# A change to a kernel

A Trainium2 kernel in raw Bass. Each change is traced through the code before it is run; then its result is given, and at the end why.

## The inputs

From the reference program:

~~~python
kernel_name = 'mk_decoder_postln_d1_seqx_r8_d5aff5'
~~~

The reference program's inputs, by name, type and shape:

~~~text
x: float32 [64, 64, 256]
ctx_2048: float32 [64, 64, 256]
mask_1xSxS2_ff0: float32 [1, 64, 64]
L0_attn_qkv: float32 [256, 768]
L0_attn_o_proj: float32 [256, 256]
L0_attn_gamma: float32 [256]
L0_attn_beta: float32 [256]
L0_xattn_Wq: float32 [256, 2048]
L0_xattn_bq: float32 [2048]
L0_xattn_Wk: float32 [256, 512]
L0_xattn_bk: float32 [512]
L0_xattn_Wv: float32 [256, 512]
L0_xattn_bv: float32 [512]
L0_xattn_Wo: float32 [2048, 256]
L0_xattn_qn_w: float32 [128]
L0_xattn_kn_w: float32 [128]
L0_ffn_gate_w: float32 [64, 256]
L0_ffn_gu_w: float32 [64, 128, 256]
L0_ffn_dp_w: float32 [64, 256, 64]
L0_ffn_sh_gate_w: float32 [64, 256]
L0_ffn_sh_up_w: float32 [64, 256]
L0_ffn_sh_down_w: float32 [256, 64]
L0_ffn_sh_gate1_w: float32 [1, 256]
~~~

## The kernel

This version passes the check below. Parts that the changes do not touch are left out, as marked.

~~~python
from collections import namedtuple
from contextlib import ExitStack
import concourse.bass as bass
from concourse import mybir
F32 = mybir.dt.float32
F32R = mybir.dt.float32r
BF16 = mybir.dt.bfloat16
I32 = mybir.dt.int32
U32 = mybir.dt.uint32
ALU = mybir.AluOpType
ACT = mybir.ActivationFunctionType
AX = mybir.AxisListType
P = 128
B, S, D = 64, 64, 256
# ... lines 15 to 20 left out
EXPERTS, INNER, TOP_K = 64, 64, 8
# ... lines 22 to 24 left out
XW = 272
SLOT8, TOK, GATE = D, D + TOP_K, D + TOP_K + 1
# ... lines 27 to 50 left out
def decoder(nc, x, ctx, mask, qkv, o_proj, gamma, beta, wq, bq, wk, bk, wv, bv, wo, qn_w, kn_w, router, gate_up,
# ... lines 52 to 67 left out
    xrow = [kept.enter_context(nc.sbuf_tensor(f"xrow{n}", [P, XW], F32)) for n in range(2)]
    with ExitStack() as place:
        dp = place.enter_context(nc.sbuf_tensor("dp", [P, DP_W], F32))
        gu = place.enter_context(nc.sbuf_tensor("gu", [P, GU_W], F32))
        places = place.enter_context(nc.sbuf_tensor("places", [1, 2 * TILE_ROWS], I32))
        rows = place.enter_context(nc.sbuf_tensor("rows", [1, 2 * TILE_ROWS], I32))
        slot_of = place.enter_context(nc.sbuf_tensor("slot_of", [P, 3, 2 * SPARSE_STEPS], F32))
    attention = {name: nc.alloc_semaphore(name) for name in ATTENTION_SIGNALS}
    attention_phase(nc, attention, x, ctx, mask, qkv, o_proj, gamma, beta, wq, bq, wk, bk, wv, bv, wo, qn_w, kn_w,
                    router, x1_d, slot_d, row_d, meta_d, place_d, first_d, bound_d, count, jump, gate_up, down, gu, dp,
                    places, rows, slot_of, weights, scattered, xrow)
# ... lines 79 to 85 left out
Tile = namedtuple("Tile", "n slot uses")
def wait_alone(eng, signal, count, held):
    eng.wait_ge(signal, count)
    eng.sem_inc(held)
# ... lines 90 to 100 left out
qt_copied scored cross_masked cross_max cross_shifted cross_exp cross_sum cross_recip cross_probs cross_pt
cross_pt_copied cross_out ot_hi ot_lo cross_proj h2_done h2_stats h2_moments h2_var h2_rstd x2_normed x2_transposed
x2t_copied routed logits_copied top8 top_removed top_mask top_bias route_exp shared_exp route_kept route_sum
shared_plus route_recip shared_gate route_w
pool_held rows_cleared slots_cleared pages_cleared rows_numbered order_made tables_made
mid_step beyond_found beyond_moved moved
counted_up found row_found depth tables_out
token_named ranked placed counted slots_kept slots_sorted meta_stored row_stored0 row_stored1
""".split()
def attention_phase(nc, sig, x, ctx, mask, qkv, o_proj, gamma, beta, wq, bq, wk, bk, wv, bv, wo, qn_w, kn_w, router,
                    x1_d, slot_d, row_d, meta_d, place_d, first_d, bound_d, count, jump, gate_up, down, gu, dp,
                    places, rows, slot_of, weights, scattered, xrow):
    with ExitStack() as stack:
        def sb(name, shape, dt=F32):
            return stack.enter_context(nc.sbuf_tensor(name, shape, dt))
# ... lines 116 to 139 left out
        with nc.sbuf_tensor("wo_stage", [P, HEADS * D], F32) as wo_stage:
# ... lines 141 to 197 left out
        before = sb("before", [P, P], BF16)
# ... lines 199 to 211 left out
        meta = sb("meta", [P, 2 * EXPERTS])
# ... lines 213 to 215 left out
        sh_e = sb("sh_e", [P, 1])
        sh_p = sb("sh_p", [P, 1])
        def bank(name, n):
            return stack.enter_context(nc.psum_tensor(name, [P, n, 512], F32))
# ... lines 220 to 225 left out
        def at(tile, stage, *which):
            if tile is not None:
                stage(tile.n, *which)
        def at_slot(tile, stage, *which):
            if tile is not None:
                stage(tile, *which)
# ... lines 232 to 260 left out
        def _(sp):
# ... lines 262 to 277 left out
            def store_row(tile):
                t, slot, uses = tile
                wait_alone(sp, sig["x2_normed"], t + 1, sig["sp_held"])
                wait_alone(sp, sig["token_named"], t + 1, sig["sp_held"])
                wait_alone(sp, sig["shared_gate"], t + 1, sig["sp_held"])
                sp.wait_ge(sig["slots_sorted"], t + 1)
                sp.dma_start(row_d[bass.ts(t, P), :], xrow[slot][:, :])\
                    .then_inc(sig[f"row_stored{slot}"], 16)
            def store_meta(t):
                wait_alone(sp, sig["slots_kept"], t + 1, sig["sp_held"])
                sp.wait_ge(sig["route_w"], t + 1)
                sp.dma_start(meta_d[bass.ts(t, P), :], meta[:, :]).then_inc(sig["meta_stored"], 16)
# ... lines 290 to 332 left out
            def step(a, b, c, d, e, f):
# ... lines 334 to 347 left out
                at_slot(e, store_row)
# ... lines 349 to 377 left out
            sp.wait_ge(sig["meta_stored"], 16 * TILES)
            for slot in range(2):
                sp.wait_ge(sig[f"row_stored{slot}"], 16 * (TILES // 2))
        @block.gpsimd
        def _(pool):
            nc.gpsimd.memset(minus_half[:, :], -0.5).then_inc(sig["constants"], 1)
            for slot in range(2):
                nc.gpsimd.memset(xrow[slot][:, :], 0.0).then_inc(sig["rows_cleared"], 1)
# ... lines 386 to 397 left out
            for slot in range(2):
                nc.gpsimd.iota(xrow[slot][:, TOK:TOK + 1], [[0, 1]], base=COLS * P * (slot - 2), channel_multiplier=COLS,
                               allow_small_or_imprecise_dtypes=True).then_inc(sig["rows_numbered"], 1)
            nc.gpsimd.iota(which[:, :], [[1, 3]], base=0, channel_multiplier=3,
                           allow_small_or_imprecise_dtypes=True).then_inc(sig["tables_made"], 1)
            pool.wait_ge(sig["order_made"], 1)
            nc.gpsimd.affine_select(out=p1t[:, :], in_=p1t[:, :], compare_op=ALU.is_ge, fill=0.0,
                                    base=-1, pattern=[[1, P]], channel_multiplier=-1).then_inc(sig["order_made"], 1)
            pool.wait_ge(sig["order_made"], 2)
            nc.gpsimd.tensor_copy(before[:, :], p1t[:, :]).then_inc(sig["tables_made"], 1)
            nc.gpsimd.memset(identity[:, :], 0.0).then_inc(sig["identity_zeroed"], 1)
            nc.gpsimd.memset(causal[:, :], 0.0).then_inc(sig["causal_zeroed"], 1)
            pool.wait_ge(sig["identity_zeroed"], 1)
            nc.gpsimd.affine_select(out=identity[:, :], in_=identity[:, :], compare_op=ALU.not_equal, fill=1.0,
                                    base=0, pattern=[[-1, P]], channel_multiplier=1).then_inc(sig["identity_made"], 1)
            pool.wait_ge(sig["causal_zeroed"], 1)
            nc.gpsimd.affine_select(out=causal[:, :], in_=causal[:, :], compare_op=ALU.is_ge, fill=MASKED,
                                    base=0, pattern=[[-1, P]], channel_multiplier=1).then_inc(sig["causal_half"], 1)
            pool.wait_ge(sig["causal_half"], 1)
            nc.gpsimd.affine_select(out=causal[:, 0:S], in_=causal[:, 0:S], compare_op=ALU.is_ge, fill=MASKED,
                                    base=S - 1, pattern=[[0, S]], channel_multiplier=-1)\
                .then_inc(sig["causal_made"], 1)
            pool.wait_ge(sig["constants"], 1)
            pool.wait_ge(sig["norm_loaded"], 32)
            def ahead(i):
                if i == 1:
                    pool.wait_ge(sig["wkv_hi"], 1)
                    nc.gpsimd.tensor_tensor(flat(wkv_w[LO][:, :, :]), kv_stage,
                                            flat(wkv_w[HI][:, :, :]).bitcast(F32), ALU.subtract)\
                        .then_inc(sig["wkv_lo"], 1)
            def power(done, out_, base, width, start, n1):
                pool.wait_ge(sig[start], n1)
                nc.gpsimd.tensor_tensor(out_, base, minus_half[:, 0:width], ALU.pow).then_inc(sig[done], 1)
            def power_x(t):
                power("x_rstd", x_rs[:, :], x_ve[:, :], 1, "x_var", t + 1)
            def power_h1(t):
                power("h1_rstd", h1_rs[:, :], h1_ve[:, :], 1, "h1_var", t + 1)
            def power_h2(t):
                power("h2_rstd", h2_rs[:, :], h2_ve[:, :], 1, "h2_var", t + 1)
            def scale_x(t):
                pool.wait_ge(sig["x_hat"], t + 1)
                nc.gpsimd.tensor_tensor(x_g[:, :], x_hat[:, :], gamma_b[:, :], ALU.mult).then_inc(sig["x_scaled"], 1)
                pool.wait_ge(sig["x_scaled"], t + 1)
                nc.gpsimd.tensor_tensor(x_n[:, :], x_g[:, :], beta_b[:, :], ALU.add).then_inc(sig["x_normed"], 1)
            def power_queries(t, n):
                heads = slice(n * half, (n + 1) * half)
                power("q_rstd", q2_rs[:, heads], q2_ve[:, heads], half, "q_var", 2 * t + n + 1)
            def power_keys(t):
                power("k_rstd", k2_rs[:, :], k2_ve[:, :], KV, "k_var", t + 1)
            def scale_queries(t):
                pool.wait_ge(sig["q_rstd"], 2 * t + 2)
                nc.gpsimd.tensor_tensor(q2s[:, half:, :], q2[:, half:, :],
                                        q2_rs[:, half:].unsqueeze(2).to_broadcast([P, half, HD]),
                                        ALU.mult).then_inc(sig["q_normed_b"], 1)
            def scale_keys(t):
                pool.wait_ge(sig["k_rstd"], t + 1)
                nc.gpsimd.tensor_tensor(k2s[:, :, :], k2[:, :, :], k2_rs[:, :].unsqueeze(2).to_broadcast([P, KV, HD]),
                                        ALU.mult).then_inc(sig["k_normed"], 1)
            def bias_values(t):
                if isinstance(t, int) and t == 0:
                    pool.wait_ge(sig["small_loaded"], 16 * SMALL)
                pool.wait_ge(sig["v2_copied"], t + 1)
                pool.wait_ge(sig["cross_out"], 2 * t)
                nc.gpsimd.tensor_tensor(flat(v2[:, :, :]), v2_new[:, :], bkv_b[:, KW:2 * KW], ALU.add)\
                    .then_inc(sig["v2_biased"], 1)
            def scatter(tile, k):
                t, slot, uses = tile
                if k == 0:
                    if isinstance(t, int) and t == 0:
                        pool.wait_ge(sig["slots_cleared"], 16 * (EXPERTS // 8))
                    for name in ("x2_normed", "token_named", "shared_gate", "slots_sorted"):
                        wait_alone(pool, sig[name], t + 1, sig["pool_held"])
                nc.gpsimd.indirect_dma_start(
                    out=slot_d[:, :],
                    out_offset=bass.IndirectOffsetOnAxis(ap=xrow[slot][:, SLOT8 + k:SLOT8 + k + 1].bitcast(U32), axis=0),
                    in_=xrow[slot][:, :], in_offset=None, bounds_check=SLOT_ROWS - 1, oob_is_err=False)\
                    .then_inc(scattered[slot], 16)
            def step(a, b, c, d, e, f):
                at(d, power_keys)
                at(d, scale_keys)
                at(d, scale_queries)
# ... lines 479 to 498 stand in the diff
                wait_alone(pool, sig["q_biased"], 4 * t + 1, sig["pool_held"])
            def far_pages_ready():
                pool.wait_ge(sig["pages_cleared"], 16 * FAR_STEPS)
            pipeline(pool, step, ahead=ahead, middle=far_pages_ready)
        @block.tensor
        def _(pe):
            def transpose_in(target, source):
                for c in range(C):
                    last = nc.tensor.transpose(target[:, c * P:(c + 1) * P], source[:, c * P:(c + 1) * P],
                                               identity[:, :])
                return last
            def product(target, left, right):
                for n, (a, b) in enumerate(PASSES):
                    for c in range(C):
                        last = nc.tensor.matmul(target, left[a][:, c, :], right(b, c), start=(n == 0 and c == 0),
                                                stop=(n == len(PASSES) - 1 and c == C - 1))
                return last
            def x_transpose(t):
                pe.wait_ge(sig["x_normed"], t + 1)
                pe.wait_ge(sig["qkt_copied"], t)
                transpose_in(bank_a[:, 0, :], x_n).then_inc(sig["xn_transposed"], 1)
            def self_project(t):
                if isinstance(t, int) and t == 0:
                    pe.wait_ge(sig["qkv_lo"], 1)
                pe.wait_ge(sig["xn_lo"], t + 1)
                product(bank_a[:, 1, :], xnt, lambda b, c: qkv_w[b][:, c, 0:2 * D]).then_inc(sig["qk_projected"], 1)
                product(bank_a[:, 0, 0:D], xnt, lambda b, c: qkv_w[b][:, c, 2 * D:3 * D])\
                    .then_inc(sig["v_projected"], 1)
            def self_transpose(t):
                pe.wait_ge(sig["qk_copied"], t + 1)
                pe.wait_ge(sig["v_copied"], t + 1)
                for c in range(2 * C):
                    last = nc.tensor.transpose(bank_a[:, 0, c * P:(c + 1) * P], qk[:, c * P:(c + 1) * P],
                                               identity[:, :])
                last.then_inc(sig["qk_transposed"], 1)
            def self_score(t):
                pe.wait_ge(sig["qkt_copied"], t + 1)
                for c in range(C):
                    last = nc.tensor.matmul(bank_a[:, 1, 0:P], qkt[:, c, :], qkt[:, C + c, :], start=(c == 0),
                                            stop=(c == C - 1))
                last.then_inc(sig["self_scored"], 1)
            def self_probs_transpose(t):
                pe.wait_ge(sig["self_probs"], t + 1)
                pe.wait_ge(sig["x1_lo"], t)
                nc.tensor.transpose(bank_b[:, 0, 0:P], p1n[:, :], identity[:, :]).then_inc(sig["self_pt"], 1)
            def self_attend(t):
                pe.wait_ge(sig["self_pt_copied"], t + 1)
                for c in range(C):
                    last = nc.tensor.matmul(bank_b[:, 0, c * P:(c + 1) * P], v[:, c * P:(c + 1) * P], p1t[:, :],
                                            start=True, stop=True)
                last.then_inc(sig["self_out"], 1)
            def self_output(t):
                if isinstance(t, int) and t == 0:
                    pe.wait_ge(sig["small_loaded"], 16 * SMALL)
                pe.wait_ge(sig["self_ot"], t + 1)
                for c in range(C):
                    last = nc.tensor.matmul(bank_b[:, 0, 0:D], o1t[:, c, :], o_w[:, c, :], start=(c == 0),
                                            stop=(c == C - 1))
                last.then_inc(sig["self_proj"], 1)
            def x1_transpose(t):
                pe.wait_ge(sig["x1_normed"], t + 1)
                transpose_in(bank_b[:, 0, :], x1).then_inc(sig["x1_transposed"], 1)
            def query_project(t, g):
                if isinstance(t, int) and t == 0 and g == 0:
                    pe.wait_ge(sig["wq_lo"], 1)
                if g == 0:
                    pe.wait_ge(sig["x1_lo"], t + 1)
                if g < 2:
                    pe.wait_ge(sig["cross_masked"], 2 * t)
                elif g == 2:
                    pe.wait_ge(sig["kt_copied"], t)
                    if not (isinstance(t, int) and t < 3):
                        pe.wait_ge(sig["counted"], t - 2)
                else:
                    pe.wait_ge(sig["q_biased"], 4 * t + 1)
                product(turns[g % 3], x1t, lambda b, c: wq_w[b][:, c, g * 512:(g + 1) * 512])\
                    .then_inc(sig["q_projected"], 1)
            def key_project(t):
                if isinstance(t, int) and t == 0:
                    pe.wait_ge(sig["wkv_lo"], 1)
# ... lines 579 to 642 left out
            def x2_transpose(tile):
                t, slot, uses = tile
# ... lines 645 to 647 left out
                transpose_in(bank_r, xrow[slot]).then_inc(sig["x2_transposed"], 1)
# ... lines 649 to 662 left out
            def step(a, b, c, d, e, f):
                at(c, self_attend)
                at(d, query_transpose, 0)
                at_slot(f, x2_transpose)
# ... lines 667 to 691 left out
        def _(act):
# ... lines 693 to 759 left out
            def route_exp(t):
# ... lines 761 to 763 left out
                nc.scalar.activation(sh_e[:, :], logits[:, EXPERTS:EXPERTS + 1], ACT.Exp, scale=-1.0)\
                    .then_inc(sig["shared_exp"], 1)
# ... lines 766 to 801 left out
        def _(dve):
# ... lines 803 to 805 left out
            def moments(source, stat, mv, ve, name, n1):
                nc.vector.bn_stats(stat[:, :], source[:, :]).then_inc(sig[name + "_stats"], 1)
                wait_alone(dve, sig[name + "_stats"], n1, sig["dve_held"])
                nc.vector.bn_aggr(mv[:, :], stat[:, :]).then_inc(sig[name + "_moments"], 1)
                dve.wait_ge(sig[name + "_moments"], n1)
                nc.vector.tensor_scalar_add(ve[:, :], mv[:, 1:2], LN_EPS).then_inc(sig[name + "_var"], 1)
            def normalise(done, target, source, mv, rs, name, n1):
                dve.wait_ge(sig[name + "_rstd"], n1)
# ... lines 814 to 832 left out
            def self_normalise(t):
                dve.wait_ge(sig["self_exp"], t + 1)
                nc.vector.reciprocal(p1_rec[:, :], p1_sum[:, :]).then_inc(sig["self_recip"], 1)
# ... lines 836 to 850 left out
                low("x1_lo", flat(x1t[LO][:, :, :]), bank_b[:, 0, 0:D], flat(x1t[HI][:, :, :]), "x1_hi", t + 1)
            def ctx_low(t):
                low("ctx_lo", flat(ctxt[LO][:, :, :]), flat(ctx_in[:, :, :]), flat(ctxt[HI][:, :, :]), "ctx_hi", t + 1)
            def bias_keys(t):
                dve.wait_ge(sig["k_projected"], t + 1)
                nc.vector.tensor_tensor(flat(k2[:, :, :]), turns[1], bkv_b[:, 0:KW], ALU.add)\
                    .then_inc(sig["k_biased"], 1)
            def mean_square(ss, ve, name, count):
                dve.wait_ge(sig[name + "_sumsq"], count)
                nc.vector.tensor_scalar(ve, ss, 1.0 / HD, RMS_EPS, ALU.mult, ALU.add)\
                    .then_inc(sig[name + "_var"], 1)
            def key_square(t):
                mean_square(k2_ss[:, :], k2_ve[:, :], "k", t + 1)
                if isinstance(t, int) and t == 0:
                    low("wo_lo", flat(wo_w[LO][:, :, :]), wo_stage[:, :], flat(wo_w[HI][:, :, :]), "wo_hi", 1)
            def query_bias(t, g):
                dve.wait_ge(sig["q_projected"], 4 * t + g + 1)
                nc.vector.tensor_tensor(q_work[:, g * 512:(g + 1) * 512], turns[g % 3],
                                        bq_b[:, g * 512:(g + 1) * 512], ALU.add).then_inc(sig["q_biased"], 1)
            def query_square(t, n):
                heads = slice(n * half, (n + 1) * half)
                mean_square(q2_ss[:, heads], q2_ve[:, heads], "q", 4 * t + 2 * n + 2)
            def query_norm(t):
                dve.wait_ge(sig["q_rstd"], 2 * t + 1)
                nc.vector.tensor_tensor(q2s[:, 0:half, :], q2[:, 0:half, :],
                                        q2_rs[:, 0:half].unsqueeze(2).to_broadcast([P, half, HD]), ALU.mult)\
                    .then_inc(sig["q_normed_a"], 1)
            def cross_mask(t, n):
                dve.wait_ge(sig["scored"], 2 * t + n + 1)
                nc.vector.tensor_tensor(s2[:, :, n, :], bank_c[:, n, :].rearrange("p (a e) -> p a e", e=S),
                                        mask_t[:, :].unsqueeze(1).to_broadcast([P, PAIRS, S]), ALU.add)\
                    .then_inc(sig["cross_masked"], 1)
            rows = s2[:, :, :, :].rearrange("p a b c -> p (a b) c")
            def cross_max(t):
                dve.wait_ge(sig["cross_masked"], 2 * t + 2)
                nc.vector.reduce_max(s2_max[:, :], rows, AX.X).then_inc(sig["cross_max"], 1)
            def cross_shift(t):
                dve.wait_ge(sig["cross_max"], t + 1)
                nc.vector.tensor_tensor(rows, rows, s2_max[:, :].unsqueeze(2).to_broadcast([P, HEADS, S]),
                                        ALU.subtract).then_inc(sig["cross_shifted"], 1)
            def cross_sum(t):
                dve.wait_ge(sig["cross_exp"], t + 1)
                nc.vector.tensor_reduce(s2_sum[:, :], rows, AX.X, ALU.add).then_inc(sig["cross_sum"], 1)
                dve.wait_ge(sig["cross_sum"], t + 1)
                nc.vector.reciprocal(s2_rec[:, :], s2_sum[:, :]).then_inc(sig["cross_recip"], 1)
            def cross_normalise(t):
                dve.wait_ge(sig["cross_recip"], t + 1)
                nc.vector.tensor_tensor(rows, rows, s2_rec[:, :].unsqueeze(2).to_broadcast([P, HEADS, S]),
                                        ALU.mult).then_inc(sig["cross_probs"], 1)
            def cross_out_low(t, m):
                for n in range(2):
                    low("ot_lo", o2t[LO][:, m * half:(m + 1) * half, n * S:(n + 1) * S],
                        bank_d[:, n, :].rearrange("p (h s) -> p h s", s=S),
                        o2t[HI][:, m * half:(m + 1) * half, n * S:(n + 1) * S], "ot_hi", 4 * t + 2 * m + n + 1)
            def x2_add(t):
                dve.wait_ge(sig["cross_proj"], t + 1)
                dve.wait_ge(sig["x1_res_loaded"], 16 * t + 16)
                nc.vector.tensor_tensor(h2[:, :], x1_res[:, :], bank_d[:, 0, 0:D], ALU.add).then_inc(sig["h2_done"], 1)
                dve.wait_ge(sig["h2_done"], t + 1)
                moments(h2, h2_stat, h2_mv, h2_ve, "h2", t + 1)
            def x2_norm(tile):
                t, slot, uses = tile
                if isinstance(t, int) and t < 2:
                    dve.wait_ge(sig["rows_numbered"], 2)
                else:
                    dve.wait_ge(scattered[slot], 16 * TOP_K * uses)
                    dve.wait_ge(sig[f"row_stored{slot}"], 16 * uses)
                normalise("x2_normed", xrow[slot][:, 0:D], h2, h2_mv, h2_rs, "h2", t + 1)
                token = xrow[slot][:, TOK:TOK + 1]
                nc.vector.tensor_scalar_add(token, token, float(2 * COLS * P)).then_inc(sig["token_named"], 1)
            def route_choose(t):
                n1 = t + 1
                dve.wait_ge(sig["routed"], n1)
                nc.vector.tensor_copy(logits[:, :], bank_r[:, 0:EXPERTS + 1]).then_inc(sig["logits_copied"], 1)
                wait_alone(dve, sig["logits_copied"], n1, sig["dve_held"])
                nc.vector.max(top[:, :], logits[:, 0:EXPERTS]).then_inc(sig["top8"], 1)
                dve.wait_ge(sig["top8"], n1)
                nc.vector.tensor_scalar_mul(top_neg[:, :], top[:, 0:1], -1.0).then_inc(sig["top_bias"], 1)
                nc.vector.match_replace(rest[:, :], top[:, :], logits[:, 0:EXPERTS], REMOVED)\
                    .then_inc(sig["top_removed"], 1)
# ... lines 931 to 948 stand in the diff
                dve.wait_ge(sig["meta_stored"], 16 * t)
                nc.vector.tensor_scalar_mul(meta[:, EXPERTS:], rkept[:, :], rrec[:, :]).then_inc(sig["route_w"], 1)
            half_way = []
            def mid_way():
                half_way.append(True)
                dve.wait_ge(sig["counted"], MIDDLE)
                nc.vector.tensor_tensor(pages[:, :], count[:, :], starts[:, :], ALU.subtract)\
                    .then_inc(sig["mid_step"], 1)
                dve.wait_ge(sig["mid_step"], 1)
                nc.vector.tensor_scalar(pages_i[0][:, :], pages[:, :], float(P - 1 - NEAR), 0.0, ALU.add, ALU.max)\
                    .then_inc(sig["mid_step"], 1)
                dve.wait_ge(sig["mid_step"], 2)
                nc.vector.tensor_scalar(pages_i[1][:, :], pages_i[0][:, :], 7, None, ALU.logical_shift_right)\
                    .then_inc(sig["mid_step"], 1)
                dve.wait_ge(sig["mid_step"], 3)
                nc.vector.tensor_copy(pages[:, :], pages_i[1][:, :]).then_inc(sig["mid_step"], 1)
                nc.vector.tensor_copy(scan[0][:, EXPERTS:], pages_i[1][:, :]).then_inc(sig["mid_step"], 1)
                for k in range(6):
                    dve.wait_ge(sig["mid_step"], 5 + k)
                    old, new, d = scan[k % 2], scan[1 - k % 2], 1 << k
                    nc.vector.tensor_tensor(new[:, EXPERTS:], old[:, EXPERTS:], old[:, EXPERTS - d:2 * EXPERTS - d],
                                            ALU.add).then_inc(sig["mid_step"], 1)
                dve.wait_ge(sig["mid_step"], 11)
                nc.vector.tensor_tensor(pages[:, :], scan[0][:, EXPERTS:], pages[:, :], ALU.subtract)\
                    .then_inc(sig["mid_step"], 1)
                dve.wait_ge(sig["mid_step"], 12)
                nc.vector.tensor_scalar(extra[:, :], pages[:, :], float(P), float(FAR_ROW), ALU.mult, ALU.add)\
                    .then_inc(sig["mid_step"], 1)
                dve.wait_ge(sig["mid_step"], 13)
                nc.vector.tensor_tensor(jump[:, :], extra[:, :], ends[:, :], ALU.subtract).then_inc(sig["mid_step"], 1)
                dve.wait_ge(sig["mid_step"], 14)
            def place(tile):
                t, slot, uses = tile
                n1 = t + 1
                if isinstance(t, int) and t == 0:
                    dve.wait_ge(sig["tables_made"], TABLES)
                else:
                    dve.wait_ge(sig["counted"], t)
                dve.wait_ge(sig["ranked"], n1)
                nc.vector.tensor_tensor(ranks[:, :], bank_r[:, 0:EXPERTS], count[:, :], ALU.add)\
                    .then_inc(sig["placed"], 1)
                nc.vector.tensor_tensor(count[:, :], bank_r[:, EXPERTS:2 * EXPERTS], count[:, :], ALU.add)\
                    .then_inc(sig["counted"], 1)
                dve.wait_ge(sig["placed"], n1)
                if half_way:
                    n2 = t + (1 - MIDDLE)
                    nc.vector.tensor_tensor(beyond[:, :], ranks[:, :], ends[:, :], ALU.is_ge)                        .then_inc(sig["beyond_found"], 1)
                    dve.wait_ge(sig["beyond_found"], n2)
                    nc.vector.tensor_tensor(extra[:, :], beyond[:, :], jump[:, :], ALU.mult)                        .then_inc(sig["beyond_moved"], 1)
                    dve.wait_ge(sig["beyond_moved"], n2)
                    nc.vector.tensor_tensor(ranks[:, :], ranks[:, :], extra[:, :], ALU.add).then_inc(sig["moved"], 1)
                    dve.wait_ge(sig["moved"], n2)
                nc.vector.tensor_tensor(meta[:, 0:EXPERTS], ranks[:, :], chosen[:, :], ALU.mult)\
                    .then_inc(sig["slots_kept"], 1)
                wait_alone(dve, sig["slots_kept"], n1, sig["dve_held"])
                nc.vector.max(xrow[slot][:, SLOT8:SLOT8 + TOP_K].bitcast(U32), meta[:, 0:EXPERTS])\
                    .then_inc(sig["slots_sorted"], 1)
            scratch = stage_b[:, 0:16 * EXPERTS].rearrange("p (n e) -> p n e", e=EXPERTS)
            counts, tiles, opened = (scratch[:, n, :] for n in range(3))
            junk = scratch[:, 3:11, :]
            small = stage_b[:, 16 * EXPERTS:16 * EXPERTS + 96].rearrange("p (n c) -> p n c", c=3)
            expert, pair, group, by_pair, by_group, earlier, n_to, n_before, depth, jump_to, jump_before, jumped, moved, held, \
                far, over, back, skipped, row, start, short, first, base_row, scaled = (small[:, n, :] for n in range(24))
            rowi, place_of = (whole_small[:, n, :, :] for n in range(2))
            cum = scan[0][:, EXPERTS:]
            def table_counts():
                dve.wait_ge(sig["counted"], TILES)
                nc.vector.tensor_tensor(counts, count[:, :], starts[:, :], ALU.subtract)\
                    .then_inc(sig["counted_up"], 1)
                dve.wait_ge(sig["counted_up"], 1)
                nc.vector.tensor_scalar_add(pages_i[0][:, :], counts, float(P - 1)).then_inc(sig["counted_up"], 1)
            def table_whole():
                dve.wait_ge(sig["counted_up"], 2)
                nc.vector.tensor_scalar(pages_i[1][:, :], pages_i[0][:, :], 7, None, ALU.logical_shift_right)\
                    .then_inc(sig["counted_up"], 1)
            def table_tiles():
                dve.wait_ge(sig["counted_up"], 3)
                nc.vector.tensor_copy(tiles, pages_i[1][:, :]).then_inc(sig["counted_up"], 1)
                nc.vector.tensor_copy(cum, pages_i[1][:, :]).then_inc(sig["counted_up"], 1)
            def table_scan(k):
                dve.wait_ge(sig["counted_up"], 5 + k)
                old, new = scan[k % 2], scan[1 - k % 2]
                d = 1 << k
                nc.vector.tensor_tensor(new[:, EXPERTS:], old[:, EXPERTS:], old[:, EXPERTS - d:2 * EXPERTS - d],
                                        ALU.add).then_inc(sig["counted_up"], 1)
            def table_opened():
                dve.wait_ge(sig["counted_up"], 11)
                nc.vector.tensor_tensor(opened, cum, tiles, ALU.subtract).then_inc(sig["counted_up"], 1)
            def table_find(c):
                dve.wait_ge(sig["counted_up"], 12)
                if c:
                    dve.wait_ge(sig["found"], 8 * c)
                i = which[:, c:c + 1]
                nc.vector.tensor_scalar(junk[:, 0, :], cum, i, None, ALU.is_le, ALU.add, accum_out=expert[:, c:c + 1])\
                    .then_inc(sig["found"], 1)
                nc.vector.tensor_scalar(junk[:, 1, 0:EXPERTS // 2], scan[0][:, EXPERTS + 1::2], i, None, ALU.is_le,
                                        ALU.add, accum_out=pair[:, c:c + 1]).then_inc(sig["found"], 1)
                nc.vector.tensor_scalar(junk[:, 7, 0:EXPERTS // 6], scan[0][:, EXPERTS + 5::6], i, None, ALU.is_le,
                                        ALU.add, accum_out=group[:, c:c + 1]).then_inc(sig["found"], 1)
                for n, (out, bound, values) in enumerate(((earlier, cum, tiles), (n_before, cum, counts), (n_to, opened, counts),
                                           (jump_before, cum, jump[:, :]), (jump_to, opened, jump[:, :]))):
                    nc.vector.scalar_tensor_tensor(junk[:, n + 2, :], bound, i, values, ALU.is_le, ALU.mult,
                                                   accum_out=out[:, c:c + 1]).then_inc(sig["found"], 1)
            def table_depth():
                dve.wait_ge(sig["found"], 24)
                nc.vector.tensor_tensor(depth, which[:, :], earlier, ALU.subtract).then_inc(sig["depth"], 1)
                nc.vector.tensor_tensor(held, n_to, n_before, ALU.subtract).then_inc(sig["depth"], 1)
                nc.vector.tensor_tensor(jumped, jump_to, jump_before, ALU.subtract)\
                    .then_inc(sig["depth"], 1)
                nc.vector.tensor_scalar(start, expert, float(REGION), 1.0, ALU.mult, ALU.add)\
                    .then_inc(sig["depth"], 1)
                nc.vector.tensor_scalar(scaled, expert, float(INNER), None, ALU.mult)\
                    .then_inc(sig["depth"], 1)
                nc.vector.tensor_scalar(place_of[:, :, 1], expert, float(D), None, ALU.mult)\
                    .then_inc(sig["depth"], 1)
                nc.vector.tensor_scalar(by_pair, pair, -float(2 * INNER * GROUP - 1), None, ALU.mult)\
                    .then_inc(sig["row_found"], 1)
                nc.vector.tensor_scalar(by_group, group, float(2 * INNER * GROUP - GROUP), None, ALU.mult)\
                    .then_inc(sig["row_found"], 1)
                dve.wait_ge(sig["row_found"], 2)
                nc.vector.tensor_tensor(by_group, by_group, by_pair, ALU.add)\
                    .then_inc(sig["row_found"], 1)
                dve.wait_ge(sig["row_found"], 3)
                nc.vector.scalar_tensor_tensor(rowi[:, :, 1], expert, float(INNER * GROUP), by_group,
                                               ALU.mult, ALU.add).then_inc(sig["depth"], 1)
            def table_rows():
                dve.wait_ge(sig["depth"], 7)
                nc.vector.tensor_scalar(far, depth, float(REGION // P), None, ALU.is_ge)\
                    .then_inc(sig["depth"], 1)
                nc.vector.scalar_tensor_tensor(over, depth, -float(P), held, ALU.mult, ALU.add)\
                    .then_inc(sig["depth"], 1)
                nc.vector.scalar_tensor_tensor(place_of[:, :, 0], pair, 512.0 - 2 * INNER, scaled,
                                               ALU.mult, ALU.add).then_inc(sig["depth"], 1)
                dve.wait_ge(sig["depth"], 10)
                nc.vector.tensor_scalar(short, over, -float(P), 0.0, ALU.add, ALU.min)\
                    .then_inc(sig["depth"], 1)
                nc.vector.tensor_tensor(moved, far, jumped, ALU.mult).then_inc(sig["depth"], 1)
                nc.vector.tensor_tensor(skipped, far, depth, ALU.mult).then_inc(sig["depth"], 1)
            def table_starts():
                dve.wait_ge(sig["depth"], 13)
                nc.vector.scalar_tensor_tensor(back, depth, float(REGION // P), short, ALU.is_lt,
                                               ALU.mult).then_inc(sig["depth"], 1)
                nc.vector.scalar_tensor_tensor(bounds[:, 1, :], skipped, -float(P), held, ALU.mult, ALU.add)\
                    .then_inc(sig["depth"], 1)
                nc.vector.tensor_tensor(base_row, start, moved, ALU.add).then_inc(sig["depth"], 1)
                dve.wait_ge(sig["depth"], 16)
                nc.vector.scalar_tensor_tensor(row, depth, float(P), back, ALU.mult, ALU.add)\
                    .then_inc(sig["depth"], 1)
                dve.wait_ge(sig["depth"], 17)
                nc.vector.tensor_scalar(first, row, 0.0, None, ALU.max).then_inc(sig["depth"], 1)
                dve.wait_ge(sig["depth"], 18)
                nc.vector.scalar_tensor_tensor(bounds[:, 2, :], depth, float(P), first, ALU.mult,
                                               ALU.subtract).then_inc(sig["depth"], 1)
                nc.vector.tensor_tensor(rowi[:, :, 0], first, base_row, ALU.add).then_inc(sig["depth"], 1)
                nc.vector.tensor_tensor(bounds[:, 0, :], first, base_row, ALU.add).then_inc(sig["depth"], 1)
            def step(a, b, c, d, e, f):
# ... lines 1105 to 1116 stand in the diff
                at(d, cross_shift)
                at(c, x1_low)
                at(b, self_normalise)
                at(a, x_low)
                at(d, cross_sum)
                at(d, cross_normalise)
                at(c, ctx_low)
                at(c, query_bias, 0)
                at(e, x2_add)
                at(c, query_bias, 1)
                at(c, query_bias, 2)
                at(c, query_bias, 3)
                at(c, query_square, 0)
                at_slot(e, x2_norm)
                at(c, bias_keys)
                at(c, query_norm)
                at(c, query_square, 1)
                at(c, key_square)
                at(d, cross_out_low, 0)
            def ahead(i):
                if i == 0:
                    dve.wait_ge(sig["causal_made"], 1)
                elif i == 2:
                    dve.wait_ge(sig["small_loaded"], 16 * SMALL)
                    nc.vector.tensor_tensor(qn_c[:, :], qn_c[:, :], kn_c[:, :], ALU.mult)\
                        .then_inc(sig["key_scale_a"], 1)
                    dve.wait_ge(sig["key_scale_a"], 1)
                    nc.vector.tensor_scalar_mul(key_scale[:, :], qn_c[:, :], float(HD) ** -0.5)\
                        .then_inc(sig["key_scale"], 1)
            pipeline(dve, step, ahead=ahead, middle=mid_way)
            for make in (table_counts, table_whole, table_tiles):
                make()
            for k in range(6):
                table_scan(k)
            table_opened()
            for c in range(3):
                table_find(c)
            for make in (table_depth, table_rows, table_starts):
                make()
COMBINE_SIGNALS = """
shared_in rows_in0 rows_in1 rows_in2 rows_in3 rows_in4 weighed gathered chained stats moments var rstd normed constants4
 out_stored0 out_stored1 out_stored2 out_stored3
""".split()
EXPERT_SIGNALS = """
slots_in metas_in
identity_zeroed3 identity_made3 numbered
slots_numbered slots_open
x_in0 x_in1 x_in2 x_in3 x_in4 x_in5 x_in6 x_in7
x_turned x_copied gate_up_done silu_done gated inner_turned inner_copied y_ready y_copied
row_matched row_named row_bounded
y_stored0 y_stored1 y_stored2 y_stored3 y_scattered0 y_scattered1 y_scattered2 y_scattered3
slots_as_float w_matched w_kept w_summed
""".split()
def expert_phase(nc, sig, end, out, slot_d, row_d, meta_d, y_d, shared_d, place_d, first_d, bound_d, count, jump, w8, gu, dp,
                 places, rows, slot_of, weights, scattered, down):
    with ExitStack() as stack:
        def sb(name, shape, dt=F32):
            return stack.enter_context(nc.sbuf_tensor(name, shape, dt))
        LOADS = 5
        BY_PE = 4
        BY_DVE = TOP_K - BY_PE
        results = [sb(f"results{n}", [P, TOP_K, D]) for n in range(LOADS)]
        weighed = [sb(f"weighed{n}", [P, BY_PE, D]) for n in range(3)]
        total = [sb(f"total{n}", [P, D]) for n in range(4)]
        result = [sb(f"result{n}", [P, D]) for n in range(4)]
        sb("down_home_rest", [P, DP_W - (LOADS * TOP_K + 3 * BY_PE + 8) * D])
        shared_late = sb("shared_late", [P, TILES - 2 * KEPT, D])
        sb("gate_up_home_rest", [P, GU_W - (TILES - 2 * KEPT) * D])
        sb("tables_home", [P, 4 * TILE_ROWS + 6 * SPARSE_STEPS])
        stat = sb("stat", [P, 2, 6])
        mv = sb("mv", [P, 4, 2])
        ve = sb("ve", [P, 4])
        rs = sb("rs", [P, 4])
        minus_half = sb("minus_half4", [P, 1])
        identity = sb("identity3", [P, P])
        x_in = [sb(f"x_rows{n}", [P, 2, XW]) for n in range(8)]
        xt = [sb(f"x_turned{n}", [P, 2, C, P]) for n in range(2)]
        silu = [sb(f"silu{n}", [P, 2, INNER]) for n in range(2)]
        inter = [sb(f"inter{n}", [P, 2, INNER]) for n in range(2)]
        inter_t = [sb(f"inter_t{n}", [P, P]) for n in range(2)]
# ... lines 1197 to 1209 left out
        def bank(name, n):
            return stack.enter_context(nc.psum_tensor(name, [P, n, 512], F32))
# ... lines 1212 to 1228 left out
        def y_free(s):
# ... lines 1230 to 1233 left out
            uses = sum(order[k][0] == order[s][0] and not stays(k) for k in range(s % 4, s + 1, 4))
            if sparse(s):
                return sig[f"y_scattered{s % 4}"], 32 * uses
            return sig[f"y_stored{s % 4}"], 16 * uses
# ... lines 1238 to 1243 left out
        def _(sp):
# ... lines 1245 to 1277 left out
            def load(s):
# ... lines 1279 to 1281 left out
                if number(s) == 0:
                    sp.wait_ge(weights["tables_in"], 48)
                    for slot in range(2):
                        sp.wait_ge(scattered[slot], 16 * TOP_K * (TILES // 2))
# ... lines 1286 to 1486 left out
        def _(dve):
# ... lines 1488 to 1536 left out
            def copy_y(s):
# ... lines 1538 to 1545 left out
                for j in range(2):
                    last = nc.vector.scalar_tensor_tensor(home[:, j, :], bank_y[:, j, 0:D],
                                                          x_in[s % 8][:, j, GATE:GATE + 1], x_in[s % 8][:, j, 0:D],
# ... lines 1549 to 1663 left out
~~~

## The check

Each version is built for the chip and then run in the instruction-level simulator with its race detector on. The run must end, and the outputs must be finite and agree with the reference within bounds. A version can fail by a data race, a semaphore race, a deadlock, NaN or inf, wrong values, a read of memory that it has not written, or a refusal by the build. The simulator fills memory that was never written with NaN and refuses most reads of bytes that still belong to an earlier tile. The race detector takes semaphore waits and drains, with what follows from them, as order. Queue order serves between TensorE's matmuls and transposes, except in the row-tile case below; on another engine it does not order a compute instruction's write after an earlier compute instruction's read, whatever the distance. It also counts as data races, when nothing orders them, two engines on one PSUM bank and 32-partition quadrant, reads included; two matmuls from different row tiles of one tiling mode into one bank and quadrant; and two Pool instructions in which different Q7 cores both read or both write the same 16 partitions, the cores being counted from each operand's start partition. A wait on an engine's compute instruction covers its earlier compute instructions. Most reads of SBUF or PSUM bytes last written under another tensor's name are refused, padding included.

## Change 1, to the kernel above

~~~diff
--- before.py
+++ after.py
@@ -479,20 +479,23 @@
                 at(a, power_x)
                 at(c, power_h1)
                 at(a, scale_x)
-                at(d, bias_values)
                 for k in range(0, 2):
                     at_slot(f, scatter, k)
-                at(d, exponentials_made)
+                at(d, bias_values)
+                at(d, scores_masked)
                 for k in range(2, 4):
                     at_slot(f, scatter, k)
-                at(c, first_queries_biased)
+                at(d, exponentials_made)
                 for k in range(4, 6):
                     at_slot(f, scatter, k)
-                at(e, power_h2)
+                at(c, first_queries_biased)
                 for k in range(6, TOP_K):
                     at_slot(f, scatter, k)
+                at(e, power_h2)
                 at(c, power_queries, 0)
                 at(c, power_queries, 1)
+            def scores_masked(t):
+                wait_alone(pool, sig["cross_masked"], 2 * t + 2, sig["pool_held"])
             def exponentials_made(t):
                 wait_alone(pool, sig["cross_exp"], t + 1, sig["pool_held"])
             def first_queries_biased(t):
@@ -931,18 +934,21 @@
                 dve.wait_ge(sig["top_removed"], n1)
                 nc.vector.tensor_tensor(chosen[:, :], rest[:, :], logits[:, 0:EXPERTS], ALU.not_equal)\
                     .then_inc(sig["top_mask"], 1)
+            def shared_plus(t):
+                dve.wait_ge(sig["shared_exp"], t + 1)
+                nc.vector.tensor_scalar_add(sh_p[:, :], sh_e[:, :], 1.0).then_inc(sig["shared_plus"], 1)
+            def shared_gate(tile):
+                t, slot, uses = tile
+                dve.wait_ge(sig["shared_plus"], t + 1)
+                nc.vector.reciprocal(xrow[slot][:, GATE:GATE + 1], sh_p[:, :]).then_inc(sig["shared_gate"], 1)
             def route_weigh(tile):
                 t, slot, uses = tile
                 n1 = t + 1
                 dve.wait_ge(sig["top_mask"], n1)
                 dve.wait_ge(sig["route_exp"], n1)
                 nc.vector.tensor_tensor(rkept[:, :], rexp[:, :], chosen[:, :], ALU.mult).then_inc(sig["route_kept"], 1)
-                dve.wait_ge(sig["shared_exp"], n1)
-                nc.vector.tensor_scalar_add(sh_p[:, :], sh_e[:, :], 1.0).then_inc(sig["shared_plus"], 1)
                 dve.wait_ge(sig["route_kept"], n1)
                 nc.vector.tensor_reduce(rsum[:, :], rkept[:, :], AX.X, ALU.add).then_inc(sig["route_sum"], 1)
-                dve.wait_ge(sig["shared_plus"], n1)
-                nc.vector.reciprocal(xrow[slot][:, GATE:GATE + 1], sh_p[:, :]).then_inc(sig["shared_gate"], 1)
                 dve.wait_ge(sig["route_sum"], n1)
                 nc.vector.reciprocal(rrec[:, :], rsum[:, :]).then_inc(sig["route_recip"], 1)
                 dve.wait_ge(sig["route_recip"], n1)
@@ -1105,12 +1111,14 @@
                 at(a, x_moments)
                 at(f, route_choose)
                 at(c, x1_add)
+                at(f, shared_plus)
                 at(a, x_norm)
+                at_slot(f, shared_gate)
                 at(c, x1_norm)
+                at_slot(f, place)
+                at(e, cross_out_low, 1)
                 at_slot(f, route_weigh)
-                at(e, cross_out_low, 1)
                 at(b, self_mask)
-                at_slot(f, place)
                 at(d, cross_mask, 0)
                 at(d, cross_mask, 1)
                 at(d, cross_max)
~~~

### Trace

1. Hunks in order.
- Pool `step`: `bias_values` moves behind scatters 0-1, a new `scores_masked` (`cross_masked`, `pool_held`) follows it, and `exponentials_made`, `first_queries_biased` and `power_h2` each slide behind one more scatter pair.
- DVE functions: `shared_plus` and `shared_gate` leave `route_weigh` (`sh_e`, `sh_p`, `xrow[slot]` column GATE, two semaphores).
- DVE `step`: `shared_plus` goes after `x1_add` and `shared_gate` after `x_norm`; `place` rises to just after `x1_norm`; `route_weigh` falls behind `cross_out_low(e, 1)`. This touches `meta`, `ranks`, `count`, `chosen`, `bank_r` and `xrow`.

2. Pool order: can the new waits form a ring? `scatter(f, 0)` waits `slots_sorted`, made in `place`. In the DVE step, `x_norm` and `x1_norm` precede `place` and need `x_rstd` and `h1_rstd`; Pool issues `power_x` and `power_h1` before the scatters. `scores_masked` waits `cross_masked` at 2t+2 (2 for t=0), met by two `cross_mask` calls after `place`; no Pool work listed later feeds those masks on DVE. `power_h2(e)` now follows the last scatters, with `q_biased` 4t+1 awaited before; `query_bias(c, 0)` precedes `x2_add(e)`, and `x2_norm(e)` stands further on. No ring shows on Pool and DVE. `pool_held` is raised only by Pool in the printed lines.

3. Shared gate: is `sh_p` written before it is read, and safely reused? `shared_plus(t)` increments to t+1, and `shared_gate` opens with `dve.wait_ge(sig["shared_plus"], t + 1)`. For t=1 the write of `sh_p` follows tile 0's reciprocal read. That read is earlier on DVE than `placed`, and `dve.wait_ge(sig["placed"], n1)` in `place(0)` covers it. The GATE column belongs to a slot freed by `x2_norm`, which waits `scattered[slot]` and `row_stored{slot}` a stage earlier. This closes. The ACT line's waits before `sh_e` (lines 761 to 763) are left out.

4. `place` earlier: who supplies `ranked`? The PE lines are left out (649 to 662, 667 to 691), so whether PE puts the ranking behind work needing `cross_out_low(e, 1)` or `self_mask` cannot be settled. The same holds for ACT's order before `shared_exp`. Both remain open, not findings.

5. `chosen` and `count`: `slots_kept` reads `chosen` in `place`, closed by `wait_alone(dve, sig["slots_kept"], n1, sig["dve_held"])`; `route_kept` reads it later and `dve.wait_ge(sig["route_kept"], n1)` closes that before the next `route_choose`. `count` keeps its own `counted` wait. Both are sound.

6. `meta`: the writers are `place`, `nc.vector.tensor_tensor(meta[:, 0:EXPERTS], ranks...)`, and `route_weigh`, `tensor_scalar_mul(meta[:, EXPERTS:], ...)`. The DMA reader is `sp.dma_start(meta_d[bass.ts(t, P), :], meta[:, :])`, raising `meta_stored` by 16. There is one `meta` buffer, [P, 128], so the DMA of tile t-1 must finish reading before tile t writes either half. The only wait for that in the printed DVE code is `dve.wait_ge(sig["meta_stored"], 16 * t)` in `route_weigh`.

Before the change, `route_weigh(t)` came before `place(t)`, so that one wait stood above both writes. Now `place(t)` runs first.

7. By hand. t=0: `place(0)` writes columns 0:64, `route_weigh(0)` waits `meta_stored` ≥ 0 and writes 64:128; SP waits `slots_kept` 1 and `route_w` 1, then issues the DMA. t=1: `place(1)` waits `counted` 1, `ranked` 2 and `placed` 2, then writes columns 0:64. `meta_stored` ≥ 16 is awaited only later, in `route_weigh(1)`. A middle tile, t=16: the DVE has seen at most `meta_stored` ≥ 240, from `route_weigh(15)`, while the DMA of tile 15 brings 256. The last, t=31: 480 seen, 496 needed.

8. Can another wait order it? `row_stored` and `scattered` count other DMAs, and the Trainium skill on DMA says two DMAs through one engine are not ordered; only the full completion count shows that data has landed. `route_w` and the SP queue order the DMA's issue, not its completion. The `beyond_*` and `moved` waits are DVE's own. No printed wait between the tile-0 DMA and the `place(1)` write follows from `meta_stored`. A step's time between them is distance, not order.

9. Reverse direction: `store_meta` waits `slots_kept` and `route_w`, both t+1, so its own tile's data is complete. Only the overwrite is loose.

10. Weighing: no printed wait orders the write of `meta[:, 0:64]` after the previous tile's store, and a missing order does not depend on timing for a race detector. A deadlock through the unseen PE or ACT order is possible only. The forecast is a data race on `meta` in SBUF, DVE write against SP DMA read, first at tile 1.

Verdict before the run: it fails with a data race (chance of passing: 7 in 100).

### Result

The version failed with a data race.

~~~text
RaceCondition: Single-core race (core 0)
WRITE(meta) without proper synchronization with prior op READ(meta) that updates meta_stored to 464, but this WRITE only waited on meta_stored >= 448. The prior op is SDMA packets on HWDGE queue of SP (qSPDynamicHW) engines 0,1,2,3,4,5,6,7,8,9,10,11,12,13,14,15 (#246 on engine 0).
Prior Instruction I-514 :  SP DMACopy wait:S[route_w]>=29 out=[dt.float32@route_scratch_set+458752:[[128, 128], [1, 128]]] in=[dt.float32@meta_set:[[128, 128], [1, 128]]] queue=qSPDynamicHW mode=Copy oob_is_err=True cce_op=AluOpType.bypass single_packet=False ant_dge_precooked=True  update:S[meta_stored]+=16
Current Instruction I-5177 : DVE TensorTensor wait:S[moved]>=15 out=[dt.float32@meta_set:[[128, 128], [1, 64]]] in=[dt.float32@ranks_set:[[64, 128], [1, 64]], dt.bfloat16@chosen_set:[[64, 128], [1, 64]]] op=AluOpType.mult  update:S[slots_kept]++1
~~~

## Trying a fix

Steps 6 and 7 found this fault. The READ is the store of tile 28 (`route_w` 29, `meta_stored` to 464 = 16 * 29); the WRITE is `place(29)`, covered only to 448 by `route_weigh(28)`. The repair puts the 16 * t wait above the first `meta` write, in `place`.

~~~diff
--- before.py
+++ after.py
@@ -953,5 +953,4 @@
                 nc.vector.reciprocal(rrec[:, :], rsum[:, :]).then_inc(sig["route_recip"], 1)
                 dve.wait_ge(sig["route_recip"], n1)
-                dve.wait_ge(sig["meta_stored"], 16 * t)
                 nc.vector.tensor_scalar_mul(meta[:, EXPERTS:], rkept[:, :], rrec[:, :]).then_inc(sig["route_w"], 1)
             half_way = []
@@ -1005,4 +1004,5 @@
                     nc.vector.tensor_tensor(ranks[:, :], ranks[:, :], extra[:, :], ALU.add).then_inc(sig["moved"], 1)
                     dve.wait_ge(sig["moved"], n2)
+                dve.wait_ge(sig["meta_stored"], 16 * t)
                 nc.vector.tensor_tensor(meta[:, 0:EXPERTS], ranks[:, :], chosen[:, :], ALU.mult)\
                     .then_inc(sig["slots_kept"], 1)
~~~

At t=29 `place` now waits for 464 before writing columns 0:64, and `route_weigh` follows it on DVE, so both halves are covered. The awaited store needs `slots_kept` and `route_w` at t, both made in the preceding step, so no ring appears. The wait stands where `route_weigh` stood before the change. What remains is a second fault in left-out PE or ACT lines, such as reuse of `bank_r` or `sh_e`; that is the main doubt. Chance of passing: 86 in 100.

The patched version passed the check.

The run confirms that one wait, moved from `route_weigh` to just above the first `meta` write in `place`, is enough in the simulator; the patched version was not run on a chip. It cures the fault: the DMA's read is now ordered before both writes. All of change 1's reordering stays. The overlap that it removes, `place` writing `meta` while the previous store is still in flight, was the fault itself. The wait now also stands ahead of `cross_out_low(e, 1)`, as it did before change 1. Where SP's `step` calls `store_meta` is in left-out lines, so the try's claim that no ring appears rests on the run and not on the printed code. The forecast's doubt about left-out PE and ACT lines did not come true.

## Why change 1 failed

The deciding rule shows in the message: a compute engine's write of a buffer that a DMA reads must be ordered after that read by semaphore waits or drains, with what follows from them; a wait for that DMA's full count, by the writing engine or through another engine that has waited for it, gives that order. Before the change, `route_weigh` came first, so its wait protected both writes. The Trainium skill on DMA says that only the full count shows that the data has landed, so on a chip tile 28's stored slots could be partly tile 29's: harm (not run).

The trace in hindsight. The forecast of the trace was right. Steps 6 to 8 decided it, and their counts recompute (240 against 256, 480 against 496).

Step 10's "first at tile 1" is not borne out by the report, which falls at the write of tile 29. Why the report falls at 29 is not printed.

Step 4 rightly left its questions open, since they rest on left-out PE and ACT lines. The patched version keeps the same order of `place` and of the Pool waits, so its pass settles those deadlock doubts for the simulator, and step 2's as well.

To carry over. When a change swaps two writers of one single-buffered tile that a DMA stores, check that the wait for the previous store stands before whichever write now comes first.
